# A change to a kernel

A Trainium2 kernel in raw Bass. Each change is traced through the code before it is run; then its result is given, and at the end why.

## The inputs

From the reference program:

~~~python
kernel_name = 'mk_prb_d2_jaxref_r4_91a37f'
~~~

The reference program's inputs, by name, type and shape:

~~~text
L0_attn_x: float32 [1, 4096, 256]
L0_attn_Wq: float32 [1024, 256]
L0_attn_Wk: float32 [1024, 256]
L0_attn_Wv: float32 [1024, 256]
L0_attn_Wo: float32 [256, 1024]
L0_attn_Wg: float32 [16, 256]
L0_attn_Wb: float32 [16, 256]
L0_attn_cq_w: float32 [1024, 1, 4]
L0_attn_cq_b: float32 [1024]
L0_attn_ck_w: float32 [1024, 1, 4]
L0_attn_ck_b: float32 [1024]
L0_attn_cv_w: float32 [1024, 1, 4]
L0_attn_cv_b: float32 [1024]
L0_ffn_router_w: float32 [16, 256]
L0_ffn_router_bias: float32 [16]
L0_ffn_up_proj: float32 [16, 256, 128]
L0_ffn_gate_proj: float32 [16, 256, 128]
L0_ffn_down_proj: float32 [16, 128, 256]
L0_ffn_sh_gate: float32 [256, 256]
L0_ffn_sh_up: float32 [256, 256]
L0_ffn_sh_down: float32 [256, 256]
L1_attn_Wq: float32 [256, 256]
L1_attn_bq: float32 [256]
L1_attn_Wk: float32 [256, 256]
L1_attn_bk: float32 [256]
L1_attn_Wv: float32 [256, 256]
L1_attn_bv: float32 [256]
L1_attn_Wo: float32 [256, 256]
L1_attn_bo: float32 [256]
L1_ffn_router_prob: float32 [4, 512, 4]
L1_ffn_norm_w: float32 [256]
L1_ffn_norm_b: float32 [256]
L1_ffn_q_w: float32 [256, 256]
L1_ffn_q_b: float32 [256]
L1_ffn_k_w: float32 [256, 256]
L1_ffn_k_b: float32 [256]
L1_ffn_v_w: float32 [256, 256]
L1_ffn_v_b: float32 [256]
L1_ffn_o_w: float32 [256, 256]
L1_ffn_o_b: float32 [256]
~~~

## The kernel

This version passes the check below. Parts that the changes do not touch are left out, as marked.

~~~python
from contextlib import ExitStack
import numpy as np
import concourse.bass as bass
from concourse import mybir
F32 = mybir.dt.float32
F16 = mybir.dt.float16
U32 = mybir.dt.uint32
ALU = mybir.AluOpType
ACT = mybir.ActivationFunctionType
AX = mybir.AxisListType
P = 128
T = 4096
D = 256
KC = D // P
NT = T // P
BLK = 512
NB = T // BLK
H0, KD = 16, 64
NPAIR = H0 * KD // P
C = 64
# ... lines 21 to 24 left out
NE, HID = 16, 128
# ... lines 26 to 30 left out
HF = 8
DF = D // HF
EX = 4
EPS = 1e-5
QK_SCALE = 32.0
SCORE_SCALE = D ** -0.5 / QK_SCALE ** 2
CONST_COLS = {}
def shape_constants():
    p = np.arange(P)
    half, s = p // C, p % C
# ... lines 41 to 72 left out
    at = 0
# ... lines 74 to 81 left out
def spread(ap, shape):
    return ap.to_broadcast(shape)
def looped(nc, eng, count):
    return nc.Fori(0, count, engines=[eng.engine], hint_back_edge=True)
def wait_apart(eng, g, *waits):
    values = [eng.to_reg(value) for _, value in waits]
    eng.wait_ge(g.const_in, 16)
    for (sem, _), value in zip(waits, values):
        eng.wait_ge(sem, value)
def wait_each(eng, *waits):
    for sem, value in waits:
        eng.wait_ge(sem, value)
def phase_norm_router(nc, g, ctx):
    def sb(name, shape, dt=F32):
        return ctx.enter_context(nc.sbuf_tensor(name, shape, dt))
    def ps(name, shape):
        return ctx.enter_context(nc.psum_tensor(name, shape, F32))
    sems = []
    def sem(name):
        sems.append(ctx.enter_context(nc.semaphore(name)))
        return sems[-1]
# ... lines 103 to 111 left out
    GATES = 2 * NPAIR
# ... lines 113 to 123 left out
    both = sb("both", [P, NT, NE])
# ... lines 125 to 154 left out
    xt_d, stage_d, kept_d, lin_d, z_d = (sem(s) for s in ("xt_d", "stage_d", "kept_d", "lin_d", "z_d"))
# ... lines 156 to 158 left out
        sem(s) for s in ("tile_sum_d", "tile_sum_s", "sum_before_d", "n_tok_d", "n_tok_s", "above_d", "n_tile_d", "n_tile_b_d"))
    last_tile_d, last_tile_s, done_by_d, owner_d, owner_s, slot_mm, picked_d, slot_d, slot_s = (
        sem(s) for s in ("last_tile_d", "last_tile_s", "done_by_d", "owner_d", "owner_s", "slot_mm", "picked_d", "slot_d", "slot_s"))
# ... lines 162 to 192 left out
    def _(dve):
# ... lines 194 to 202 left out
        def normalise(i, odd, uses):
            dve.wait_ge(rstd_d, i + 1)
            if not isinstance(uses, int) or uses > 0:
                dve.wait_ge(rows_out[odd], uses * 16)
            for r in range(G):
                v.tensor_scalar(xn[:, odd, r, :], x_all[:, bass.ds(i * G + r, 1), :].rearrange("p a d -> p (a d)"),
                                mean_var[:, r, 0:1], rstd[:, r:r + 1], ALU.subtract, ALU.mult).then_inc(xn_d, 1)
# ... lines 210 to 302 left out
        po = nc.gpsimd
# ... lines 304 to 319 left out
    def _(act):
        a = nc.scalar
        def stage(i, odd):
# ... lines 323 to 331 left out
            for q in range(P // C):
                for h in range(2):
                    at = NE + h * GATES
# ... lines 335 to 356 left out
        te = nc.tensor
# ... lines 358 to 405 left out
def phase_projections(nc, g, ctx):
    def sb(name, shape, dt=F32):
        return ctx.enter_context(nc.sbuf_tensor(name, shape, dt))
    sems = []
    def sem(name):
        sems.append(ctx.enter_context(nc.semaphore(name)))
        return sems[-1]
# ... lines 413 to 415 left out
    RING = 4
# ... lines 417 to 434 left out
    conv_in, scaled, cleared, zero_d, tiny_d, slots_out = sem("conv_in"), sem("scaled"), sem("cleared"), sem("zero"), sem("tiny"), sem("slots_out")
# ... lines 436 to 470 left out
        te = nc.tensor
# ... lines 472 to 562 left out
        po = nc.gpsimd
# ... lines 564 to 566 left out
def phase_delta(nc, g, ctx):
    def sb(name, shape, dt=F32):
        return ctx.enter_context(nc.sbuf_tensor(name, shape, dt))
    def ps(name, banks=1):
        return ctx.enter_context(nc.psum_tensor(name, [P, NPAIR, banks * C], F32))
    sems = []
    def sem(name):
        sems.append(ctx.enter_context(nc.semaphore("d_" + name)))
        return sems[-1]
# ... lines 576 to 594 left out
    both = [sb(f"both{x}", [P, NPAIR, 2 * C]) for x in range(2)]
# ... lines 596 to 609 left out
    p_o, p_u, p_kq = ps("pd_o"), ps("pd_u"), ps("pd_kq", 2)
# ... lines 611 to 615 left out
    wo_in, cleared = sem("wo_in"), sem("cleared")
    old_d, res_d, ress_d, w_d, u_d, o_d, ocp_d = (sem(s) for s in ("old", "res", "ress", "w", "u", "o", "ocp"))
# ... lines 618 to 622 left out
    first_d, turn_d, step_d, last_d, upmm_d, up_d = (sem2(s) for s in ("first", "turn", "step", "last", "upmm", "up"))
# ... lines 624 to 656 left out
        for it in range(-2, LAST + 1):
# ... lines 658 to 660 left out
    def _(sp):
        def load_sums(dst, n, swapped, done):
            for x in range(2):
                for h in range(2):
                    half = 1 - h if swapped else h
# ... lines 666 to 704 left out
    def _(pe):
        te = nc.tensor
        def product(p, h, out, to, lhs, rhs, start=True, stop=True, shared=False):
# ... lines 708 to 730 left out
        def keys(n, x):
# ... lines 732 to 1139 left out
        po = nc.gpsimd
# ... lines 1141 to 1221 left out
def phase_experts(nc, g, ctx):
    def sb(name, shape, dt=F32):
        return ctx.enter_context(nc.sbuf_tensor(name, shape, dt))
    sems = []
    def sem(name):
        sems.append(ctx.enter_context(nc.semaphore("e_" + name)))
        return sems[-1]
    RING = 8
    LEAD = RING - 2
    SUB = BLK // P
# ... lines 1232 to 1241 left out
    banks = [ctx.enter_context(nc.psum_tensor(f"e_bank{n}", [P, BLK], F32)) for n in range(8)]
# ... lines 1243 to 1249 left out
        sem(n) for n in ("xt", "xtc", "gu", "tanh", "silu", "glu", "ht", "htc", "dn", "y"))
# ... lines 1251 to 1280 left out
        te = nc.tensor
# ... lines 1282 to 1370 left out
    def _(dve):
# ... lines 1372 to 1392 left out
        def one(x, gu, h, dn):
            if gu is not None:
                act_n = act_h[:, gu % 2, :]
                dve.wait_ge(tanh_d, gu + 1)
                v.scalar_tensor_tensor(act_n, act_n, 1.0, p_gu[gu % 2][:, 0:HID], ALU.add, ALU.mult).then_inc(silu_d, 1)
# ... lines 1398 to 1400 left out
                v.tensor_tensor(hidden[:, gu % 2, :], act_n, p_gu[gu % 2][:, HID:2 * HID], ALU.mult).then_inc(glu_d, 1)
# ... lines 1402 to 1407 left out
def phase_second_norm(nc, g, ctx):
    def sb(name, shape, dt=F32):
        return ctx.enter_context(nc.sbuf_tensor(name, shape, dt))
    def ps(name):
        return ctx.enter_context(nc.psum_tensor(name, [P, 512], F32))
    sems = []
    def sem(name):
        sems.append(ctx.enter_context(nc.semaphore("s_" + name)))
        return sems[-1]
# ... lines 1417 to 1425 left out
    base = sb("base", [P, 2, D])
# ... lines 1427 to 1449 left out
    zeros = sb("zeros", [P, BLK], F16)
# ... lines 1451 to 1453 left out
    cleared = sem("cleared")
    x_d = [sem(f"x_in{r}") for r in range(2)]
    routed_in = [sem(f"routed_in{r}") for r in range(2)]
    half_d, routed_d, x1_d, st1_d, mv1_d, ve1_d, rs1_d, xn1_d, st2_d, mv2_d, ve2_d, rs2_d, z_d = (
        sem(n) for n in ("half", "routed", "x1", "st1", "mv1", "ve1", "rs1", "xn1", "st2", "mv2", "ve2", "rs2", "z"))
    xnt_d, xns_d, zt_d, zs_d, kv_d, q_d, qk_d, v_d = (sem(n) for n in ("xnt", "xns", "zt", "zs", "kv", "q", "qk", "v"))
    kpre_d, vone_d, kmin_d, kexp_d, kf_d, sum_d, acc_d, qmin_d, qmax_d, qexp_d, qf_d = (
        sem(n) for n in ("kpre", "vone", "kmin", "kexp", "kf", "sum", "acc", "qmin", "qmax", "qexp", "qf"))
    f_d, hi_d, rest_d, lo_d, vout_d, base_d = (sem(n) for n in ("f", "hi", "rest", "lo", "vout", "base"))
# ... lines 1463 to 1466 left out
    TILES = NT // EX
# ... lines 1468 to 1473 left out
    def steps(engine, one):
        def fixed(s):
            return Tile(s, s % 2, s // 2) if 0 <= s < NT else None
        for s in range(4):
            one(fixed(s + 1), fixed(s), fixed(s - 1), fixed(s - 2), fixed(s - 3))
        with looped(nc, engine, NT // 2 - 3) as i:
# ... lines 1480 to 1482 left out
        for s in range(NT - 2, NT + 3):
            one(fixed(s + 1), fixed(s), fixed(s - 1), fixed(s - 2), fixed(s - 3))
    block = ctx.enter_context(nc.Block())
    @block.sync
    def _(sp):
        rows = "(c p) n -> p c n"
        for dst, src in ((kv_w[:], g.given["lin_kv_t"].rearrange(rows, p=P)), (q_w[:], g.given["lin_q_t"].rearrange(rows, p=P)),
                         (qk_w[:], g.given["nest_qk_t"].rearrange(rows, p=P)), (v_w[:], g.given["nest_v_t"].rearrange(rows, p=P)),
                         (kv_b[:], g.given["lin_kv_b"].partition_broadcast(P)), (v_b[:], g.given["nest_v_b"].partition_broadcast(P)),
                         (q_b[:], g.given["lin_q_b"][:, :]), (qk_b[:], g.given["nest_qk_b"][:, :]), (norm_wb[:], g.given["norm_wb"][:, :, :])):
            sp.dma_start(dst, src).then_inc(w_in, 16)
        sp.wait_ge(cleared, 3)
        for n in (0, 1, NQK, NQK + 1):
            sp.dma_start(g.parts_d[n, :, T:], zeros[:]).then_inc(pad_out, 16)
        def load(n):
            sp.wait_ge(half_d, n.free)
            sp.dma_start(x_in[:, n.r, :], g.given["x"][bass.ds(n.t * P, P), :]).then_inc(x_d[n.r], 16)
        def one(ahead, a, b, c, d):
            if ahead is not None:
                load(ahead)
            if b is not None:
                wait_apart(sp, g, (base_d, b.t + 1))
                sp.dma_start(g.base_d[bass.ds(b.t * P, P), :], base[:, b.r, :]).then_inc(base_out[b.r], 16)
            if d is not None:
                wait_apart(sp, g, (qf_d, d.t + 1))
                sp.dma_start(g.lin_q_d[:, :, bass.ds(d.t * P, P)].rearrange("c p t -> p c t"), q_feat[:, d.r]).then_inc(q_out[d.r], 16)
                wait_apart(sp, g, (lo_d, d.t + 1))
                sp.dma_start(g.parts_d[:, :, bass.ds(d.t * P, P)].rearrange("n p t -> p n t"),
# ... lines 1511 to 1514 left out
        for r in range(2):
            sp.wait_ge(base_out[r], 16 * NT // 2)
            sp.wait_ge(q_out[r], 16 * NT // 2)
            sp.wait_ge(parts_out[r], 16 * NT // 2)
    @block.gpsimd
    def _(pool):
# ... lines 1521 to 1527 stand in the diff
                pool.wait_ge(x1_d, t - 1)
            for k in range(TOPK):
                po.indirect_dma_start(share[:, r, k, :], None, g.y_d[:, :], bass.IndirectOffsetOnAxis(ap=g.slot[:, t, k:k + 1], axis=0)
                                      ).then_inc(routed_in[r], 16)
        fetch(0)
        def root(a, n, mv_d, ve_d, rs_d, used_d):
            r = a.r
            wait_apart(pool, g, (used_d, a.free), (mv_d, a.t + 1))
            po.tensor_scalar(var_eps[:, r, n:n + 1], mean_var[:, r, n, 1:2], EPS, None, ALU.add).then_inc(ve_d, 1)
            pool.wait_ge(ve_d, a.t + 1)
            po.tensor_tensor(rstd[:, r, n:n + 1], var_eps[:, r, n:n + 1], g.minus_half[:], ALU.pow).then_inc(rs_d, 1)
        def add_base(a):
            pool.wait_ge(base_out[a.r], a.uses * 16)
            pool.wait_ge(xn1_d, a.t + 1)
            po.tensor_tensor(base[:, a.r, :], x1[:, a.r, :], xn1[:, a.r, :], ALU.add).then_inc(base_d, 1)
        def query_features(c):
# ... lines 1544 to 1546 left out
            po.tensor_tensor(q_feat[:, c.r], q_max[:, c.r], q_min[:, c.r], ALU.add).then_inc(qf_d, 1)
# ... lines 1548 to 1551 left out
        for s in range(NT + 3):
            a, c, d = (Tile(t, t % 2, t // 2) if 0 <= t < NT else None for t in (s, s - 2, s - 3))
            if s + 1 < NT:
# ... lines 1555 to 1565 left out
    def _(pe):
        te = nc.tensor
# ... lines 1568 to 1607 left out
        def sums(d):
# ... lines 1609 to 1613 left out
            last.then_inc(sum_d, 1)
# ... lines 1615 to 1626 left out
    def _(act):
        a_ = nc.scalar
        act.wait_ge(ready, READY)
        def key_exp(n):
            act.wait_ge(kmin_d, n.t + 1)
            a_.activation(k_min[:, n.r, :], k_min[:, n.r, :], ACT.Exp).then_inc(kexp_d, 1)
        def query_exp(n):
            act.wait_ge(qmin_d, n.t * KC + KC)
            a_.activation(q_min[:, n.r], q_min[:, n.r], ACT.Exp).then_inc(qexp_d, 1)
        def keep_turned(b):
# ... lines 1637 to 1639 left out
            a_.activation(xn1_t[:, r], p_xn[:, 0:D].rearrange("p (c t) -> p c t", c=KC), ACT.Copy).then_inc(xns_d, 1)
            wait_apart(act, g, (qk_d, b.free), (zt_d, t + 1))
            for c in range(KC):
                last = a_.activation(z_t[:, r, c, :], p_z[:, c * P:(c + 1) * P], ACT.Identity,
                                     bias=norm_t[:, 1, c, bass.ds(t, 1)], scale=norm_t[:, 0, c, bass.ds(t, 1)])
            last.then_inc(zs_d, 1)
        def high(n):
# ... lines 1647 to 1654 left out
            a_.activation(qk_parts[:, r, 0], qk_f[:, r], ACT.Copy).then_inc(hi_d, 1)
        def low(d):
            act.wait_ge(rest_d, d.t + 1)
            a_.activation(qk_parts[:, d.r, 1], qk_rest[:, d.r], ACT.Copy).then_inc(lo_d, 1)
# ... lines 1659 to 1671 left out
    def _(dve):
        v = nc.vector
        dve.wait_ge(w_in, 16 * LOADS)
        dve.wait_ge(cleared, 3)
        keep = g.c("keep").rearrange("p (c e) -> p c e", c=KC)
        for n in range(2):
            for c in range(KC):
                for e in range(EX):
                    v.tensor_scalar(norm_t[:, n, c, e * TILES:(e + 1) * TILES], spread(keep[:, c, e:e + 1], [P, TILES]),
                                    norm_wb[:, c, n:n + 1], None, ALU.mult).then_inc(ready, 1)
        v.tensor_scalar(qk_b[:], qk_b[:], QK_SCALE, None, ALU.mult).then_inc(ready, 1)
        v.memset(g.kv_sum[:], 0.0).then_inc(acc_d, 1)
        def residual(a):
# ... lines 1685 to 1687 left out
            v.tensor_tensor(x1[:, r, :], x_in[:, r, :], g.attn_tok[:, bass.ds(t, 1), :].rearrange("p a d -> p (a d)"), ALU.add).then_inc(half_d, 1)
            dve.wait_ge(routed_in[r], a.uses * 32 + 32)
            for k, (done, ready) in enumerate(((half_d, routed_d), (routed_d, x1_d))):
                dve.wait_ge(done, t + 1)
                v.scalar_tensor_tensor(x1[:, r, :], share[:, r, k, :], g.weight[:, bass.ds(t, 1), k], x1[:, r, :], ALU.mult, ALU.add).then_inc(ready, 1)
# ... lines 1693 to 1696 left out
        def normed(a):
# ... lines 1698 to 1700 left out
            v.tensor_scalar(xn1[:, r, :], x1[:, r, :], mean_var[:, r, 0, 0:1], rstd[:, r, 0:1], ALU.subtract, ALU.mult).then_inc(xn1_d, 1)
# ... lines 1702 to 1705 left out
        def nested(a):
# ... lines 1707 to 1709 left out
            v.tensor_scalar(z[:, r, :], xn1[:, r, :], mean_var[:, r, 1, 0:1], rstd[:, r, 1:2], ALU.subtract, ALU.mult).then_inc(z_d, 1)
        def keys_values(n):
            t, r = n.t, n.r
            dve.wait_ge(sum_d, n.free)
            dve.wait_ge(kf_d, n.free)
            dve.wait_ge(kv_d, t + 1)
            v.tensor_tensor(k_pre[:, r, :], p_kv[:, 0:D], kv_b[:, 0:D], ALU.add).then_inc(kpre_d, 1)
            v.tensor_tensor(v_ones[:, r, :, 0:P], p_kv[:, D:].rearrange("p (c t) -> p c t", c=KC),
                            kv_b[:, D:].rearrange("p (c t) -> p c t", c=KC), ALU.add).then_inc(vone_d, 1)
            dve.wait_ge(kpre_d, t + 1)
            v.tensor_scalar(k_min[:, r, :], k_pre[:, r, :], 0.0, None, ALU.min).then_inc(kmin_d, 1)
        def queries(n):
# ... lines 1722 to 1724 left out
            for c in range(KC):
                v.tensor_scalar(q_min[:, r, c, :], p_q[:, c * P:(c + 1) * P], q_b[:, c:c + 1], 0.0, ALU.add, ALU.min).then_inc(qmin_d, 1)
                v.tensor_scalar(q_max[:, r, c, :], p_q[:, c * P:(c + 1) * P], q_b[:, c:c + 1], 0.0, ALU.add, ALU.max).then_inc(qmax_d, 1)
            dve.wait_ge(kexp_d, t + 1)
            v.scalar_tensor_tensor(k_feat[:, r, :], k_pre[:, r, :], 0.0, k_min[:, r, :], ALU.max, ALU.add).then_inc(kf_d, 1)
# ... lines 1730 to 1736 stand in the diff
            t = d.t
            dve.wait_ge(acc_d, t + 1)
            dve.wait_ge(sum_d, t + 1)
            v.tensor_tensor(g.kv_sum[:].rearrange("p c n -> p (c n)"), g.kv_sum[:].rearrange("p c n -> p (c n)"),
                            p_sum[:, 0:KC * (P + 1)], ALU.add).then_inc(acc_d, 1)
        def one(ahead, a, b, c, d):
# ... lines 1743 to 1750 left out
            if c is not None:
                queries(c)
            if a is not None:
                nested(a)
            if c is not None:
                values(c)
        steps(dve, one)
def phase_attention(nc, g, ctx):
    def sb(name, shape, dt=F32):
        return ctx.enter_context(nc.sbuf_tensor(name, shape, dt))
    sems = []
    def sem(name):
        sems.append(ctx.enter_context(nc.semaphore("a_" + name)))
        return sems[-1]
    HP = HF // 2
    NKT = T // P
    KB = T // BLK
    SUB = BLK // P
    ROW = 3 * DF
# ... lines 1770 to 1777 stand in the diff
    ROW_AT = (ROW, ROW - DF)
# ... lines 1779 to 1821 stand in the diff
    READY = 3 * NB + sum(D >> (b * EX // NB) < D for b in range(NB)) + 2 * KC
    g.used_sems = sems
    def place(h):
        return h // (HF // KC), (h % (HF // KC)) * DF
    def blocks(engine, one):
# ... lines 1827 to 1832 stand in the diff
    def max_step(k):
        hh, rest = divmod(k, NMAX // 2)
        return (hh,) + divmod(rest, KB)
    block = ctx.enter_context(nc.Block())
    @block.sync
    def _(sp):
        def load_queries(b, p):
            for hh in range(2):
                c, at = place(2 * p + hh)
                for n, part in enumerate((0, 0, 1)):
                    sp.dma_start(queries[n * DF:(n + 1) * DF, p, hh, :],
                                 g.parts_d[part * 2 * KC + c, at:at + DF, bass.ds(b * BLK, BLK)]).then_inc(q_in[p], 16)
        for p in range(HP):
            load_queries(0, p)
            for h in (2 * p, 2 * p + 1):
                c, at = place(h)
                for n, part in enumerate((0, 1, 0)):
                    sp.dma_start(keys[n * DF:(n + 1) * DF, h, :], g.parts_d[part * 2 * KC + KC + c, at:at + DF, 0:T]).then_inc(keys_in[p], 16)
# ... lines 1851 to 1857 stand in the diff
            sp.dma_start(g.out[bass.ds(b * BLK, BLK), :].rearrange("(s p) d -> p s d", p=P), out[:]).then_inc(out_out, 16)
        def one(b, before):
# ... lines 1860 to 1866 stand in the diff
                        store(before)
                    sp.wait_ge(out_d, b * SUB)
                    sp.dma_start(base[:], g.base_d[bass.ds(b * BLK, BLK), :].rearrange("(s p) d -> p s d", p=P)).then_inc(base_in, 16)
        blocks(sp, one)
        store(NB - 1)
        sp.wait_ge(out_out, 16 * NB)
    @block.gpsimd
    def _(pool):
        po = nc.gpsimd
        po.tensor_copy(eye_h[:], g.c("eye")).then_inc(cleared, 1)
        po.memset(nest_ob[:], 0.0).then_inc(cleared, 1)
        pool.wait_ge(cleared, 2)
        po.memset(keys[ROW:KR, :, :], MAX_ROW).then_inc(cleared, 1)
        pool.wait_ge(w_in, 64)
        pool.wait_ge(cleared, 3)
        keep = g.c("keep").rearrange("p (c e) -> p c e", c=KC)
        for b in range(NB):
            e = b * EX // NB
            m = D >> e
            for c in range(KC):
                po.tensor_scalar(nest_ob[:, c, b, 0:m], nest_o[:, c, 0:m], keep[:, c, e:e + 1], None, ALU.mult).then_inc(ready, 1)
            po.tensor_tensor(bias_b[:, b, 0:m], bias[:, 0:m], nest_b[:, 0:m], ALU.add).then_inc(ready, 1)
            if m < D:
                po.tensor_copy(bias_b[:, b, m:], bias[:, m:]).then_inc(ready, 1)
        for c in range(KC):
            po.tensor_tensor(kv_block[:, c, :], g.kv_sum[:, c, 0:P], g.c("head_block"), ALU.mult).then_inc(ready, 1)
            po.tensor_scalar(ks_block[:, c, :], g.c("head_block"), g.kv_sum[:, c, P:], None, ALU.mult).then_inc(ready, 1)
        pool.wait_ge(ready, READY)
        def normalise(n, p):
# ... lines 1896 to 1916 stand in the diff
    def _(pe):
        te = nc.tensor
        def max_product(n, p, k):
            hh, sub, kb = max_step(k)
            if k >= 2 or not isinstance(n, int) or n > 0:
                pe.wait_ge(red_d, n * NMAX + (k - 1))
            for x in range(2):
                at = sub * P + x * HALF
                last = te.matmul(p_m[k % 2][x * HALF:(x + 1) * HALF, :], queries[0:ROW, p, hh, at:at + HALF],
                                 keys[0:ROW, 2 * p + hh, kb * BLK:(kb + 1) * BLK], start=True, stop=True)
            last.then_inc(mm_d, 1)
        def max_rows(n):
            wait_apart(pe, g, (neg_d, n + 1))
            for hh in range(2):
                for sub in range(SUB):
# ... lines 1932 to 1953 stand in the diff
            last.then_inc(fin_d, 1)
        pe.wait_ge(q_in[0], 16 * LOADS)
        pe.wait_ge(keys_in[0], 16 * LOADS)
        for k in range(NMAX):
            max_product(0, 0, k)
        pe.wait_ge(cleared, 3)
        max_rows(0)
        pe.wait_ge(q_in[1], 16 * LOADS)
        pe.wait_ge(keys_in[1], 16 * LOADS)
        for k in range(EARLY):
            max_product(1, 1, k)
# ... lines 1965 to 1993 stand in the diff
                        c = DENS_AT.index(j)
                        if c == 0:
                            pe.wait_ge(ready, READY)
                            pe.wait_ge(lq_in, b * 16 + 16)
                            pe.wait_ge(out_d, b * SUB)
                        else:
                            pe.wait_ge(dene_d, b * KC + c)
                        te.matmul(p_f[:], ks_block[:, c, :], lin_q[:, c, :], start=True, stop=True).then_inc(dens_d, 1)
                    if p == 3 and j in NUMS_AT:
                        c = NUMS_AT.index(j)
                        pe.wait_ge(dene_d, b * KC + KC)
                        pe.wait_ge(lin_d, b * KC + c)
                        te.matmul(p_f[:], kv_block[:, c, :], lin_q[:, c, :], start=True, stop=True).then_inc(nums_d, 1)
                    if j == NKT - 2:
                        if p == 0 and before is not None:
                            pe.wait_ge(out_d, b * SUB)
                        if p == 1:
                            pe.wait_ge(dene_d, b * KC + KC)
                        if p == 3:
# ... lines 2013 to 2020 stand in the diff
    def _(act):
        a = nc.scalar
        def copy_rows(n, p):
            act.wait_ge(row_d, n + 1)
# ... lines 2025 to 2050 stand in the diff
        def max_reduce(n, k):
            hh, sub, kb = max_step(k)
            dve.wait_ge(mm_d, n * NMAX + (k + 1))
            v.tensor_reduce(part_max[:, hh * SUB + sub, kb:kb + 1], p_m[k % 2][:], AX.X, ALU.max).then_inc(red_d, 1)
        def max_end(n):
            dve.wait_ge(row_d, n)
            dve.wait_ge(red_d, n * NMAX + NMAX)
            v.tensor_reduce(row_max[:], part_max[:], AX.X, ALU.max).then_inc(max_d, 1)
            dve.wait_ge(max_d, n + 1)
# ... lines 2060 to 2070 stand in the diff
                dve.wait_ge(out_out, b * 16)
            dve.wait_ge(fin_d, b * SUB + (s + 1))
            v.tensor_tensor(out[:, s, :], p_f[:, 0:D], base[:, s, :], ALU.add).then_inc(out_d, 1)
        for k in range(NMAX):
            max_reduce(0, k)
        max_end(0)
        for k in range(EARLY):
            max_reduce(1, k)
# ... lines 2079 to 2099 stand in the diff
                        c = DENS_AT.index(j - 1)
                        if c == 0:
                            dve.wait_ge(lin_d, b * KC)
                        dve.wait_ge(dens_d, b * KC + (c + 1))
                        v.tensor_scalar(den[:, c, :], p_f[:], 1e-6, None, ALU.add).then_inc(dene_d, 1)
                    if p in (1, 2) and j >= DENR_AT and j % 2 == 1:
                        c, i = p - 1, (j - DENR_AT) // 2
                        dve.wait_ge(dene_d, b * KC + (c + 1))
                        piece = den[:, c, i * PW:(i + 1) * PW]
                        v.reciprocal(piece, piece).then_inc(denr_d, 1)
                    if p == 3 and j - 1 in NUMS_AT:
                        c = NUMS_AT.index(j - 1)
                        if c == 0:
# ... lines 2113 to 2122 stand in the diff
            add_base(NB - 1, s)
def clear_semaphores(nc, g):
    runs = []
    for num in sorted(sem.num for sem in g.used_sems):
        if runs and num == runs[-1][1]:
            runs[-1][1] = num + 1
        else:
            runs.append([num, num + 1])
    for start, end in runs:
        nc.gpsimd.sem_clear(range(start, end))
def build(nc, shapes):
    g = Shared()
    g.given = {name: nc.dram_tensor(name, shape, F32, kind="ExternalInput").ap() for name, shape in shapes.items()}
    g.const_d = g.given["constants"]
# ... lines 2137 to 2142 left out
    g.parts_d = nc.dram_tensor("parts_d", (2 * 2 * KC, P, T + BLK), F16, kind="Internal").ap()
    g.lin_q_d = nc.dram_tensor("lin_q_d", (KC, P, T), F32, kind="Internal").ap()
    g.base_d = nc.dram_tensor("base_d", (T, D), F32, kind="Internal").ap()
    with ExitStack() as whole:
        def sb(name, shape, dt=F32):
            return whole.enter_context(nc.sbuf_tensor(name, shape, dt))
        until_norm = whole.enter_context(ExitStack())
        g.xn_t = until_norm.enter_context(nc.sbuf_tensor("xn_t_all", [P, KC, T], F32, side="right"))
# ... lines 2151 to 2155 left out
        g.slot = sb("slot", [P, NT, TOPK], U32)
        g.weight = sb("weight", [P, NT, TOPK])
        g.owner = sb("owner", [P, SLOT_TILES], U32)
        g.proj_in = whole.enter_context(nc.semaphore("proj_in"))
        g.experts_in = whole.enter_context(nc.semaphore("experts_in"))
        g.const_in = whole.enter_context(nc.semaphore("const_in"))
        rows = "(c p) n -> p c n"
        with ExitStack() as until_sum:
            def sb3(name, shape):
                return until_sum.enter_context(nc.sbuf_tensor(name, shape, F32))
# ... lines 2166 to 2168 left out
            g.expert_loads = [(g.sh_gate_sb[:], g.given["sh_gate_t"].rearrange(rows, p=P)), (g.sh_up_sb[:], g.given["sh_up_t"].rearrange(rows, p=P)),
                              (g.sh_down_sb[:], g.given["sh_down_t"].rearrange(rows, p=P))]
            with nc.sbuf_tensor("proj_w_sb", [P, 3, KC, H0 * KD], F32) as g.proj_w_sb:
                g.proj_loads = [(g.proj_w_sb[:, n], g.given[w].rearrange(rows, p=P)) for n, w in enumerate(("wk_t", "wq_t", "wv_t"))]
# ... lines 2173 to 2177 left out
                clear_semaphores(nc, g)
            g.attn_tok = until_norm.enter_context(nc.sbuf_tensor("attn_tok", [P, NT, D], F32, side="right"))
            with ExitStack() as ctx:
                phase_delta(nc, g, ctx)
            clear_semaphores(nc, g)
# ... lines 2183 to 2189 stand in the diff
        until_norm.close()
        with ExitStack() as ctx:
            phase_attention(nc, g, ctx)
INPUTS = {}
def lay_out(inputs):
# ... lines 2195 to 2213 left out
    out["lin_o_b"] = a["L1_attn_bo"]
# ... lines 2215 to 2220 left out
    out["nest_o_b"] = a["L1_ffn_o_b"]
# ... lines 2222 to 2230 left out
~~~

## The check

Each version is built for the chip and then run in the instruction-level simulator with its race detector on. The run must end, and the outputs must be finite and agree with the reference within bounds. A version can fail by a data race, a semaphore race, a deadlock, NaN or inf, wrong values, a read of memory that it has not written, or a refusal by the build. The simulator fills memory that was never written with NaN and refuses most reads of bytes that still belong to an earlier tile. The race detector takes semaphore waits and drains, with what follows from them, as order. Queue order serves between TensorE's matmuls and transposes, except in the row-tile case below; on another engine it does not order a compute instruction's write after an earlier compute instruction's read, whatever the distance. It also counts as data races, when nothing orders them, two engines on one PSUM bank and 32-partition quadrant, reads included; two matmuls from different row tiles of one tiling mode into one bank and quadrant; and two Pool instructions in which different Q7 cores both read or both write the same 16 partitions, the cores being counted from each operand's start partition. A wait on an engine's compute instruction covers its earlier compute instructions. Most reads of SBUF or PSUM bytes last written under another tensor's name are refused, padding included.

## Change 1, to the kernel above

~~~diff
--- before.py
+++ after.py
@@ -1521,7 +1521,7 @@
         po = nc.gpsimd
         po.memset(zeros[:], 0.0).then_inc(cleared, 1)
         po.memset(v_ones[:], 1.0).then_inc(cleared, 1)
-        po.memset(g.v_one[:], 1.0).then_inc(cleared, 1)
+        po.memset(g.one_v[:], 1.0).then_inc(cleared, 1)
         def fetch(t):
             r = t % 2
             if t >= 2:
@@ -1730,7 +1730,7 @@
         def values(n):
             t = n.t
             dve.wait_ge(v_d, t + 1)
-            v.tensor_tensor(g.v_one[:, bass.ds(t, 1), :, 0:3:2, :].rearrange("p a n h d -> p (a n) h d"),
+            v.tensor_tensor(g.v_one[:, bass.ds(t, 1)].rearrange("p a n h d -> p (a n) h d"),
                             p_v[:, 0:D].rearrange("p (n h d) -> p n h d", h=2, d=DF), v_b[:].rearrange("p (n h d) -> p n h d", h=2, d=DF),
                             ALU.add).then_inc(vout_d, 1)
         def sums(d):
@@ -1770,8 +1770,6 @@
     KR = ROW + 1
     VW = 2 * DF
     HALF = P // 2
-    NUM = (slice(0, DF), slice(3 * DF, P))
-    DEN = (slice(DF, 2 * DF), slice(2 * DF, 3 * DF))
     NMAX = 2 * SUB * KB
     MAX_END = NKT - 3
     EARLY = NMAX - 2 * MAX_END
@@ -1779,43 +1777,52 @@
     PIECES = 8
     PW = BLK // PIECES
     MAX_ROW = 2.0 ** 15
-    FINAL_AT = (20, 22, 24, 26)
+    FINAL_AT = (22, 24, 26, 28)
+    RING = 4
+    UNITS = 2 * NKT
+    PAIRS = NKT // 2
+    QUADS = NKT // 4
+    BLOCK_UNITS = HP * UNITS
+    TAKE_AT, DEN_AT, INVERT_AT, NORMALISE_AFTER = 2, 3, 6, 9
     DENS_AT, DENR_AT = (1, 4), 2 * PIECES + 1
     NUMS_AT = (3, 7)
     keys = sb("keys", [P, HF, T], F16)
     queries = sb("queries", [P, HP, 2, BLK], F16)
     eye_h = sb("eye_h", [P, P], F16)
-    prob = sb("prob", [P, 2, 2, BLK])
+    prob = sb("prob", [P, RING, 2, BLK])
+    pair_sum = sb("pair_sum", [P, 2, 2, 2, BLK])
     part_max = sb("part_max", [P, 2 * SUB, KB])
     row_max = sb("row_max", [P, 2 * SUB])
     neg_max = sb("neg_max", [P, 2 * SUB], F16)
-    o_raw = sb("o_raw", [P, BLK])
-    o_inv = sb("o_inv", [P, BLK])
-    o_num = sb("o_num", [P, BLK])
+    o_odd = sb("o_odd", [HALF, BLK])
+    d_odd = sb("d_odd", [HALF, BLK])
+    d_all = sb("d_all", [HALF, BLK])
+    o_inv = sb("o_inv", [HALF, BLK])
+    o_num = sb("o_num", [HALF, BLK])
     attn = sb("attn", [P, KC, BLK])
     lin_q = sb("lin_q", [P, KC, BLK])
     kv_block = sb("kv_block", [P, KC, P])
     ks_block = sb("ks_block", [P, KC, P])
     den = sb("den", [P, KC, BLK])
-    lin = sb("lin", [P, KC, BLK])
     lin_o = sb("lin_o", [P, KC, D])
     nest_o = sb("nest_o", [P, KC, D])
     nest_ob = sb("nest_ob", [P, KC, NB, D])
-    bias = sb("bias", [P, D])
-    nest_b = sb("nest_b", [P, D])
     bias_b = sb("bias_b", [P, NB, D])
     base = sb("base_block", [P, SUB, D])
     out = sb("out_tile", [P, SUB, D])
-    p_s = [ctx.enter_context(nc.psum_tensor(f"p_s{n}", [P, 2, BLK], F32)) for n in range(2)]
+    bias, nest_b = out[:, 0, :], out[:, 1, :]
+    p_s = [ctx.enter_context(nc.psum_tensor(f"p_s{n}", [P, BLK], F32)) for n in range(3)]
     p_m = [ctx.enter_context(nc.psum_tensor(f"p_m{n}", [P, BLK], F32)) for n in range(2)]
     p_o = ctx.enter_context(nc.psum_tensor("p_o", [P, BLK], F32))
+    p_d = ctx.enter_context(nc.psum_tensor("p_d", [P, BLK], F32))
     p_f = ctx.enter_context(nc.psum_tensor("p_f", [P, BLK], F32))
     w_in, cleared, ready = sem("w_in"), sem("cleared"), sem("ready")
     keys_in = [sem(f"keys_in{n}") for n in range(HP)]
     q_in = [sem(f"q_in{n}") for n in range(HP)]
     s_d, exp_d, pv_d, mm_d, red_d, max_d, neg_d, row_d, rowc_d = (
         sem(n) for n in ("s", "exp", "pv", "mm", "red", "max", "neg", "row", "rowc"))
-    o_d, num_d, inv_d, attn_d = sem("o"), sem("num"), sem("inv"), sem("attn")
+    o_d, inv_d, attn_d = sem("o"), sem("inv"), sem("attn")
+    sum_d, den_d, odd_d, dodd_d, dall_d = (sem(n) for n in ("sum", "den", "odd", "dodd", "dall"))
     lq_in, base_in, dens_d, dene_d, denr_d, nums_d, lin_d, fin_d, bb_d, out_d, out_out = (
         sem(n) for n in ("lq_in", "base_in", "dens", "dene", "denr", "nums", "lin", "fin", "bb", "out", "out_out"))
     LOADS = 6
@@ -1827,6 +1834,16 @@
         one(0, None)
         with looped(nc, engine, NB - 1) as i:
             one(i + 1, i)
+    def bank_of(p, u):
+        at = p * UNITS + u
+        return 1 if at == BLOCK_UNITS - 1 else at % 3
+    def since(p, u):
+        at = p * UNITS + u
+        return {0: 4, 1: 2, 2: 4, BLOCK_UNITS - 1: 2}.get(at, 3)
+    def rows_of(side, hh):
+        return slice((2 * side + hh) * DF, (2 * side + hh + 1) * DF)
+    def before_pair(b, before, p):
+        return b * HP + (p - 1) if p > 0 else before * HP + (HP - 1) if before is not None else None
     def max_steps(j):
         start = EARLY + 2 * j if j < MAX_END else 2 * (j - MAX_END)
         return range(start, start + 2)
@@ -1851,7 +1868,7 @@
             if p == 0:
                 for dst, src in ((lin_o[:], g.given["lin_o_t"].rearrange("(c p) n -> p c n", p=P)),
                                  (nest_o[:], g.given["nest_o_t"].rearrange("(c p) n -> p c n", p=P)),
-                                 (bias[:], g.given["lin_o_b"].partition_broadcast(P)), (nest_b[:], g.given["nest_o_b"].partition_broadcast(P))):
+                                 (bias, g.given["lin_o_b"].partition_broadcast(P)), (nest_b, g.given["nest_o_b"].partition_broadcast(P))):
                     sp.dma_start(dst, src).then_inc(w_in, 16)
         def store(b):
             sp.wait_ge(out_d, b * SUB + SUB)
@@ -1860,7 +1877,7 @@
             sp.wait_ge(nums_d, b * KC)
             sp.dma_start(lin_q[:], g.lin_q_d[:, :, bass.ds(b * BLK, BLK)].rearrange("c p t -> p c t")).then_inc(lq_in, 16)
             for p in range(HP):
-                sp.wait_ge(s_d, (b * HP + p + 1) * NKT)
+                sp.wait_ge(s_d, (b * HP + p + 1) * UNITS)
                 load_queries(b + 1, p)
                 if p == 0:
                     if before is not None:
@@ -1896,21 +1913,30 @@
             for hh in range(2):
                 c, at = place(2 * p + hh)
                 pool.wait_ge(attn_d, n * 2 + hh)
-                pool.wait_ge(num_d, n * 2 + hh + 1)
+                pool.wait_ge(o_d, n + 1)
                 pool.wait_ge(inv_d, (n + 1) * PIECES)
-                po.tensor_tensor(attn[at:at + DF, c, :], o_num[DEN[hh], :], o_inv[DEN[hh], :], ALU.mult).then_inc(attn_d, 1)
+                po.tensor_tensor(attn[at:at + DF, c, :], o_num[rows_of(0, hh), :], o_inv[rows_of(0, hh), :], ALU.mult).then_inc(attn_d, 1)
+            pool.wait_ge(attn_d, n * 2 + 2)
+        def add_pair(n, w, first):
+            pool.wait_ge(exp_d, n * UNITS + 4 * w + 4)
+            if not first or w >= 4:
+                pool.wait_ge(den_d, n * QUADS + (w // 2 - 1))
+            at = 2 * w % RING
+            po.tensor_tensor(pair_sum[:, w // 2 % 2, w % 2], prob[:, at], prob[:, at + 1], ALU.add).then_inc(sum_d, 1)
         def one(b, before):
             for p in range(HP):
-                if p == 0:
-                    if before is not None:
-                        normalise(before * HP + (HP - 1), HP - 1)
-                    pool.wait_ge(attn_d, b * HF)
-                    pool.wait_ge(base_in, b * 16 + 16)
-                    po.tensor_tensor(base[:], base[:], spread(bias_b[:, bass.ds(b, 1), :], [P, SUB, D]), ALU.add).then_inc(bb_d, 1)
-                    pool.wait_ge(bb_d, b + 1)
-                    pool.wait_ge(fin_d, b * SUB)
-                else:
-                    normalise(b * HP + (p - 1), p - 1)
+                n = b * HP + p
+                done = before_pair(b, before, p)
+                for w in range(PAIRS):
+                    add_pair(n, w, done is None)
+                    if w == NORMALISE_AFTER:
+                        if p == 1:
+                            pool.wait_ge(fin_d, b * SUB)
+                        if done is not None:
+                            normalise(done, (p - 1) % HP)
+                        if p == 2:
+                            pool.wait_ge(base_in, b * 16 + 16)
+                            po.tensor_tensor(base[:], base[:], spread(bias_b[:, bass.ds(b, 1), :], [P, SUB, D]), ALU.add).then_inc(bb_d, 1)
         blocks(pool, one)
         normalise(NB * HP - 1, HP - 1)
     @block.tensor
@@ -1932,22 +1958,29 @@
                     last = te.matmul(p_f[ROW_AT[hh]:ROW_AT[hh] + 1, sub * P:(sub + 1) * P], neg_max[:, hh * SUB + sub:hh * SUB + sub + 1], eye_h[:],
                                      start=True, stop=True)
             last.then_inc(row_d, 1)
-        def values(n, p, j, hh):
-            if hh == 0:
-                if j == 0:
-                    pe.wait_ge(o_d, n)
-                pe.wait_ge(exp_d, n * NKT + (j + 1))
-            product = te.matmul(p_o[64 * hh:64 * hh + VW, :], g.v_one[:, j, p, hh:hh + 2, :].rearrange("p a d -> p (a d)"), prob[:, j % 2, hh, :],
-                                start=j == 0, stop=j == NKT - 1)
-            if hh == 1:
-                product.then_inc(pv_d, 1)
+        def values(n, p, w):
+            if w == 0:
+                pe.wait_ge(o_d, n)
+            for side in range(2):
+                for hh in range(2):
+                    j = 2 * w + side
+                    product = te.matmul(p_o[rows_of(side, hh), :], g.v_one[:, j, p, hh, :], prob[:, j % RING, hh, :], start=w == 0, stop=w == PAIRS - 1)
+            product.then_inc(pv_d, 1)
+        def denominators(n, q):
+            if q == 0:
+                pe.wait_ge(dall_d, n)
+            pe.wait_ge(sum_d, n * PAIRS + 2 * q + 2)
+            for side in range(2):
+                for hh in range(2):
+                    product = te.matmul(p_d[rows_of(side, hh), :], g.one_v[:], pair_sum[:, q % 2, side, hh, :], start=q == 0, stop=q == QUADS - 1)
+            product.then_inc(den_d, 1)
         def final(b, s):
             if s == 0:
                 pe.wait_ge(lin_d, b * KC + KC)
                 pe.wait_ge(attn_d, b * HF + HF)
             pe.wait_ge(out_d, b * SUB + s)
             for c in range(KC):
-                te.matmul(p_f[:, 0:D], lin[:, c, s * P:(s + 1) * P], lin_o[:, c, :], start=c == 0, stop=False)
+                te.matmul(p_f[:, 0:D], den[:, c, s * P:(s + 1) * P], lin_o[:, c, :], start=c == 0, stop=False)
             for c in range(KC):
                 last = te.matmul(p_f[:, 0:D], attn[:, c, s * P:(s + 1) * P], nest_ob[:, c, bass.ds(b, 1), :].rearrange("p a d -> p (a d)"),
                                  start=False, stop=c == KC - 1)
@@ -1965,29 +1998,36 @@
         def one(b, before):
             for p in range(HP):
                 n = b * HP + p
+                done = before_pair(b, before, p)
                 nxt = (p + 1) % HP
                 nxt2 = (p + 2) % HP
                 pe.wait_ge(rowc_d, n * 2 + 2)
                 for j in range(NKT):
-                    pe.wait_ge(exp_d, n * NKT + (j - 1) if before is not None or p > 0 or j > 0 else 0)
+                    if before is not None or p > 0 or j > 0:
+                        pe.wait_ge(exp_d, n * UNITS + max(2 * j + hh - since(p, 2 * j + hh) + 1 for hh in range(2)))
                     for hh in range(2):
+                        u = 2 * j + hh
                         for x in range(2):
                             at = j * P + x * HALF
-                            last = te.matmul(p_s[j % 2][x * HALF:(x + 1) * HALF, hh, :], keys[0:KR, 2 * p + hh, at:at + HALF], queries[0:KR, p, hh, :],
+                            last = te.matmul(p_s[bank_of(p, u)][x * HALF:(x + 1) * HALF, :], keys[0:KR, 2 * p + hh, at:at + HALF], queries[0:KR, p, hh, :],
                                              start=True, stop=True)
-                    last.then_inc(s_d, 1)
+                        last.then_inc(s_d, 1)
                     if j == MAX_END:
                         pe.wait_ge(keys_in[nxt2], 16 * LOADS)
                         pe.wait_ge(q_in[nxt2], (b + 1) * (16 * LOADS) if p < HP - 2 else (b + 2) * (16 * LOADS))
-                    for k in max_steps(j):
+                    for half, k in enumerate(max_steps(j)):
                         max_product(n + 1 if j < MAX_END else n + 2, nxt if j < MAX_END else nxt2, k)
-                    for hh in range(2):
-                        if j > 0:
-                            values(n, p, j - 1, hh)
-                        elif p > 0:
-                            values(b * HP + (p - 1), p - 1, NKT - 1, hh)
-                        elif before is not None:
-                            values(before * HP + (HP - 1), HP - 1, NKT - 1, hh)
+                        if half == 0:
+                            if j % 4 == 3:
+                                values(n, p, j // 2 - 1)
+                            elif j % 4 == 1 and j > 1:
+                                values(n, p, j // 2 - 1)
+                            elif j == 1 and done is not None:
+                                values(done, (p - 1) % HP, PAIRS - 1)
+                            elif j % 4 == 2 and j > 2:
+                                denominators(n, j // 4 - 1)
+                            elif j == 2 and done is not None:
+                                denominators(done, QUADS - 1)
                     if p == 0 and before is not None and j in FINAL_AT:
                         final(before, FINAL_AT.index(j))
                     if p == 1 and j in DENS_AT:
@@ -2013,8 +2053,9 @@
                             pe.wait_ge(lin_d, b * KC + KC)
                         max_rows(n + 1)
         blocks(pe, one)
-        for hh in range(2):
-            values(NB * HP - 1, HP - 1, NKT - 1, hh)
+        pe.wait_ge(exp_d, NB * HP * UNITS)
+        values(NB * HP - 1, HP - 1, PAIRS - 1)
+        denominators(NB * HP - 1, QUADS - 1)
         for s in range(SUB):
             final(NB - 1, s)
     @block.scalar
@@ -2025,26 +2066,35 @@
             for hh in range(2):
                 a.activation(queries[ROW:KR, p, hh, :], p_f[ROW_AT[hh]:ROW_AT[hh] + 1, :], ACT.Copy).then_inc(rowc_d, 1)
         copy_rows(0, 0)
-        def take_nums(n):
-            act.wait_ge(attn_d, n * 2)
-            act.wait_ge(o_d, n + 1)
-            for hh in range(2):
-                a.activation(o_num[DEN[hh], :], o_raw[NUM[hh], :], ACT.Copy).then_inc(num_d, 1)
+        def take_odd(n):
+            act.wait_ge(o_d, n)
+            act.wait_ge(pv_d, n * PAIRS + PAIRS)
+            a.activation(o_odd[:], p_o[HALF:P, :], ACT.Copy).then_inc(odd_d, 1)
+        def take_odd_dens(n):
+            act.wait_ge(dall_d, n)
+            act.wait_ge(den_d, n * QUADS + QUADS)
+            a.activation(d_odd[:], p_d[HALF:P, :], ACT.Copy).then_inc(dodd_d, 1)
         def one(b, before):
             for p in range(HP):
                 n = b * HP + p
+                done = before_pair(b, before, p)
                 for j in range(NKT):
-                    act.wait_ge(pv_d, n * NKT + (j - 1) if before is not None or p > 0 or j > 0 else 0)
-                    act.wait_ge(s_d, n * NKT + (j + 1))
-                    a.activation(prob[:, j % 2], p_s[j % 2][:], ACT.Exp, scale=SCORE_SCALE).then_inc(exp_d, 1)
-                    if j == 1 and p > 0:
-                        take_nums(b * HP + (p - 1))
-                    elif j == 1 and before is not None:
-                        take_nums(before * HP + (HP - 1))
+                    if j % 2 == 0 and (done is not None or j >= RING):
+                        act.wait_ge(pv_d, n * PAIRS + (j // 2 - 1))
+                        act.wait_ge(sum_d, n * PAIRS + (j // 2 - 1))
+                    for hh in range(2):
+                        u = 2 * j + hh
+                        act.wait_ge(s_d, n * UNITS + (u + 1))
+                        a.activation(prob[:, j % RING, hh], p_s[bank_of(p, u)][:], ACT.Exp, scale=SCORE_SCALE).then_inc(exp_d, 1)
+                    if done is not None and j == TAKE_AT:
+                        take_odd(done)
+                    if done is not None and j == DEN_AT:
+                        take_odd_dens(done)
                     if j == NKT - 2:
                         copy_rows(n + 1, (p + 1) % HP)
         blocks(act, one)
-        take_nums(NB * HP - 1)
+        take_odd(NB * HP - 1)
+        take_odd_dens(NB * HP - 1)
     @block.vector
     def _(dve):
         v = nc.vector
@@ -2060,11 +2110,14 @@
             v.tensor_scalar(neg_max[:], row_max[:], -1.0 / MAX_ROW, None, ALU.mult).then_inc(neg_d, 1)
         def take(n):
             dve.wait_ge(attn_d, n * 2)
-            dve.wait_ge(pv_d, n * NKT + NKT)
-            v.tensor_copy(o_raw[:], p_o[:]).then_inc(o_d, 1)
+            dve.wait_ge(odd_d, n + 1)
+            v.tensor_tensor(o_num[:], p_o[0:HALF, :], o_odd[:], ALU.add).then_inc(o_d, 1)
+        def take_dens(n):
+            dve.wait_ge(dodd_d, n + 1)
+            v.tensor_tensor(d_all[:], p_d[0:HALF, :], d_odd[:], ALU.add).then_inc(dall_d, 1)
         def invert(n, i):
-            dve.wait_ge(o_d, n + 1)
-            v.reciprocal(o_inv[:, i * PW:(i + 1) * PW], o_raw[:, i * PW:(i + 1) * PW]).then_inc(inv_d, 1)
+            dve.wait_ge(dall_d, n + 1)
+            v.reciprocal(o_inv[:, i * PW:(i + 1) * PW], d_all[:, i * PW:(i + 1) * PW]).then_inc(inv_d, 1)
         def add_base(b, s):
             if s == 0:
                 dve.wait_ge(bb_d, b + 1)
@@ -2079,21 +2132,18 @@
         def one(b, before):
             for p in range(HP):
                 n = b * HP + p
-                if p > 0:
-                    done = b * HP + (p - 1)
-                elif before is not None:
-                    done = before * HP + (HP - 1)
-                else:
-                    done = None
+                done = before_pair(b, before, p)
                 for j in range(NKT):
                     if j == MAX_END:
                         max_end(n + 1)
                     for k in max_steps(j):
                         max_reduce(n + 1 if j < MAX_END else n + 2, k)
-                    if done is not None and j == 0:
+                    if done is not None and j == TAKE_AT:
                         take(done)
-                    if done is not None and j % 2 == 1 and j < 2 * PIECES:
-                        invert(done, j // 2)
+                    if done is not None and j == DEN_AT:
+                        take_dens(done)
+                    if done is not None and j % 2 == 0 and INVERT_AT <= j < INVERT_AT + 2 * PIECES:
+                        invert(done, (j - INVERT_AT) // 2)
                     if p == 0 and before is not None and j - 1 in FINAL_AT:
                         add_base(before, FINAL_AT.index(j - 1))
                     if p == 1 and j - 1 in DENS_AT:
@@ -2113,10 +2163,11 @@
                             dve.wait_ge(fin_d, b * SUB)
                             dve.wait_ge(denr_d, (b + 1) * (KC * PIECES))
                         dve.wait_ge(nums_d, b * KC + (c + 1))
-                        v.tensor_tensor(lin[:, c, :], p_f[:], den[:, c, :], ALU.mult).then_inc(lin_d, 1)
+                        v.tensor_tensor(den[:, c, :], p_f[:], den[:, c, :], ALU.mult).then_inc(lin_d, 1)
         blocks(dve, one)
         last = NB * HP - 1
         take(last)
+        take_dens(last)
         for i in range(PIECES):
             invert(last, i)
         for s in range(SUB):
@@ -2183,7 +2234,8 @@
             with ExitStack() as ctx:
                 phase_experts(nc, g, ctx)
             clear_semaphores(nc, g)
-        g.v_one = sb("v_one", [P, NT, HF // 2, 3, DF])
+        g.v_one = sb("v_one", [P, NT, HF // 2, 2, DF])
+        g.one_v = sb("one_v", [P, DF])
         g.kv_sum = sb("kv_sum", [P, KC, P + 1])
         with ExitStack() as ctx:
             phase_second_norm(nc, g, ctx)
~~~

### Trace

1. Hunks.
- `g.v_one` loses its ones column (3 to 2); new `g.one_v` [P, DF] is memset; DVE `values` writes all of `v_one[:, t]`.
- Constants: RING 4, UNITS 64, PAIRS 16, QUADS 8, BLOCK_UNITS 256. `prob` ring of 4, `pair_sum`, `o_odd`, `d_odd`, `d_all`; `lin` merged into `den`; `bias`, `nest_b` alias `out`. PSUM: `p_s` x3, new `p_d`. Semaphores sum, den, odd, dodd, dall.
- `bank_of`, `since`, `rows_of`, `before_pair`.
- SP: wait on `s_d` scaled by UNITS.
- Pool: `add_pair`, `normalise` at w == 9, base add at p == 2.
- PE: `values` per tile pair, `denominators`, one `s_d` per head.
- ACT: one exp per head, `take_odd`, `take_odd_dens`.
- DVE: `take`, `take_dens`, `invert`, product in place in `den`.

2. Space and legality. PSUM is 3+2+1+1+1 = 8 banks. SBUF per partition: `prob` +8 KiB, `pair_sum` +16, o buffers +4, `lin` -4, biases -2, `v_one` -16 KiB + 128 B. Net +6272 B; the remaining allocations are in omitted lines, so no total can be formed. The `values` and `denominators` outputs start at 0, 32, 64, 96 with K = 128: column tiles of one row tile. `take` has one PSUM input. Pool `normalise` reads two inputs with equal start partitions, 0 or 32. `cleared` still gets 3 increments, and `v_one` is now fully written by DVE.

3. Score banks. `at % 3` gives bank 0 for 252, 1 for 253, 2 for 254, and 255 is forced to 1. The previous user of unit 255 is 253 (distance 2). Unit 0 follows 252 (4), unit 1 follows 255 (2), unit 2 follows 254 (4), unit 3 follows 0 (3). All match `since`. Unit U needs exp_d >= U - since + 1. For n=0, j=1: max(-1, 1) = 1. j=2: 3. p=1, j=0: 64 + max(-2, -1) = 63. p=0, b=1, j=0: 256 + 0. General j: 2j-1, the first exp of tile j-1, whose score is already issued. No cycle arises.

4. Is `prob` complete when `values` reads it? At odd j, w = j//2-1 needs exp_d >= 4w+4 = 2j-2; the score wait gave 2j-1. At j=1 for `done`, the need is n*64 and the wait is n*64+1. The tail has `pe.wait_ge(exp_d, NB * HP * UNITS)`. Covered.

5. `prob` reuse. ACT at even j overwrites slots j%4 and j%4+1, last read as pair j/2-2, which needs pv_d and sum_d >= n*16 + j/2-1, as waited. That pair's `values` is issued at PE j-1. At j=0 the wait n*16-1 means w=14 of `done`, issued at j=31; at j=2, n*16 means w=15, issued at j=1. PE emits w=0..14 at j=3..31 plus one at j=1, 16 in total.

6. `pair_sum` reuse. `add_pair` for quad Q overwrites quad Q-2 and needs den_d >= Q-1 = n*8 + w//2-1, as waited. PE issues q at j=4q+6 (q=0..6) and q=7 at the next j=2. Pool w=4 waits for q=0 (j=6, needing sum_d >= 2). ACT at j=12 needs w=4. Pool w=0 waits for q=6 of `done` (j=30); w=2 for q=7 (j=2, needing w=15 of `done`). Each dependency points backwards.

7. `p_o` and `p_d` readers. `take_odd` at j=2 waits pv_d >= done*16+16 and o_d >= done; `take` waits odd_d; the next `values(n, 0)` at j=3 waits `o_d >= n`. DVE reaches `take` after reduces of j=2, which PE has issued. `take_odd_dens` at ACT j=3 needs PE j=2 and j=3 scores; `take_dens` follows; `denominators(n, 0)` at j=6 waits `dall_d >= n`. PE's score wait at j=4 needs only exp 7 (tile 3). Each quadrant has its own `start`, so the groups do not clear each other.

8. `o_num` overwrite. `take(done)` waits attn_d >= done*2, i.e. `normalise(done-1)`, run at w=9 of pair `done`. That wait closes `o_num`, and `o_inv` for the later `invert` instructions on the same queue.

9. `d_all` overwrite. `take_dens(n)` writes `d_all`, which `invert(n-1, i)` read earlier on DVE. Queue order does not order a write after a read there. Is there a chain? `normalise(n-1)` waits `inv_d >= n*PIECES` and increments attn_d; `take(n)` waits `attn_d >= n*2` and precedes `take_dens(n)`. The reads are complete by then.

10. `normalise` timing. Inverts run at j=6..20; Pool w=9 blocks until DVE j=20, which needs PE j=20 products, whose scores need exp 39. ACT at j=20 and 22 needs sum_d counts 9 and 10 (w=8, 9), both done before the block. Progress holds. `final(before, 0)` at j=22 waits attn_d >= before*8+8, from `normalise` at p=0, w=9, independent of PE j=22. `attn` rewrite at p=1 waits `fin_d >= b*SUB`; the next normalises follow it in queue. The closing `attn_d >= n*2+2` wait orders the following Pool instruction.

11. `den` in place. The product at p=3 waits denr_d and nums_d. `final(before)` reads `den` at p=0, j=22..28. The next write is the `tensor_scalar` at p=1, after `add_base(before, 3)` waited `fin_d` on DVE at j=29. The earlier in-place product is ordered by `dve.wait_ge(lin_d, b * KC)`.

12. `out` aliasing. Pool reads `bias`, `nest_b` at set-up, then `pool.wait_ge(ready, READY)`. `add_base(0, 0)` waits bb_d >= 1, incremented by Pool later. Same tensor name, so the reads are permitted.

13. Base add at p=2. `base` load b waits `out_d >= b*SUB`; the Pool add waits base_in; `add_base` waits bb_d. The dropped `pool.wait_ge(bb_d, b + 1)` ordered later Pool instructions. The next is `add_pair` w=10, with no wait on bb_d. Both cover 128 partitions from partition 0, so each core keeps its own 16 partitions. The preceding `normalise` is closed by the attn_d wait. After the last `add_pair`, the tail `normalise` (32 partitions, p=3, output at 64 and 96, inputs at 0 and 32) could place cores 0-1 on partitions 64-95 while the `add_pair` w=15 writes them with cores 4-5. Its wait o_d alone does not cover w=15, but `inv_d >= (n+1)*PIECES` follows dall, dodd, den and sum_d of w=15.

14. In-loop `normalise(done)` directly after `add_pair(n, 9)`. Its waits are attn_d, o_d >= done+1 and inv_d >= (done+1)*8. The last invert sits at DVE j=20, after reduces waiting on PE j=20 products, after exp_d >= 39 of pair n. That exp (tile 19, head 0) followed ACT's j=18 wait sum_d >= n*16+8, covering w=7 only. `add_pair` w=8 and w=9 are unordered against `normalise`. They write `pair_sum` partitions 64-95 with cores 4-5, while `normalise` for p-1=1 writes `attn[64:96]` with cores 0-1 counted from its start; even for done=0, hh=1 writes partitions 32-63 with cores 0-1 against cores 2-3, and reads 32-63 likewise. The removed `pool.wait_ge(attn_d, ...)` and `bb_d` waits kept such instructions apart before.

15. Weighing. Counts, banks and progress close; SBUF space is unknown. Step 14 matches the stated rule on different Q7 cores touching the same 16 partitions, first at b=0, p=1, w=9, on every schedule, provided the rule applies across tensors as worded. A data race is forecast.

Verdict before the run: it fails with a data race (chance of passing: 30 in 100).

### Result

The version failed with a data race.

~~~text
RaceCondition: Serialization hazard (Pool instruction with Q7 core 4 writing SBUF partitions 64-79 then Pool instruction with Q7 core 0 writing SBUF partitions 64-79): the earlier instruction is Pool instruction #1017 and engine Pool is only synchronized with Pool instructions through #1015 when the current instruction issues; two Q7 cores both reading, or both writing, the same 16 SBUF partitions at the same time can corrupt data and hang the Pool engine (seen on trn2 hardware). Make the Pool engine wait for the earlier instruction's completion before it issues the current one.
Earlier instruction:
I-35339 :  PL TensorTensor wait:S[a_den]>=19 out=[dt.float32@pair_sum_set+1024:[[4096, 128], [1, 1024]]] in=[dt.float32@prob_set+2048:[[4096, 128], [1, 1024]], dt.float32@prob_set+3072:[[4096, 128], [1, 1024]]] op=AluOpType.add  update:S[a_sum]++1
Current instruction:
I-35343 :  PL TensorTensor wait:S[a_inv]>=16 out=[dt.float32@attn_set+65536:[[1024, 32], [1, 512]]] in=[dt.float32@o_num_set:[[512, 32], [1, 512]], dt.float32@o_inv_set:[[512, 32], [1, 512]]] op=AluOpType.mult  update:S[a_attn]++1
~~~

## Trying a fix

Step 14 of the trace found it. Pool #1017 is `add_pair(2, 9, ...)` (`a_den` >= 19, `pair_sum` +1024); the current one is `normalise(1, 1)`, head 0 (`a_inv` >= 16, `attn` from partition 64). A wait for `sum_d` through w=9 must precede `normalise`.

~~~diff
--- before.py
+++ after.py
@@ -1934,4 +1934,5 @@
                             pool.wait_ge(fin_d, b * SUB)
                         if done is not None:
+                            pool.wait_ge(sum_d, n * PAIRS + (w + 1))
                             normalise(done, (p - 1) % HP)
                         if p == 2:
~~~

The tenth increment of `sum_d` in pair n comes from `add_pair` w=9, so the wait covers it and all earlier Pool instructions. That addition needs only what it already waited for, so no deadlock arises. Inside `normalise`, `attn_d` orders head 1 and what follows; the tail is ordered through `inv_d`. Remaining risk: a fault in later pairs or the looped blocks that the early stop hid, or wrong values. Chance of passing: 85 in 100.

The patched version passed the check.

The pass confirms that ordering `add_pair` w=9 before `normalise` removes the reported race, and that no second fault was hidden by it; the patched version was not run on a chip. The patch cures the fault. At p=1 and p=3 head 0 starts at partition 0, where the cores match, and `attn_d` covers head 1, so the wait gives up an overlap there that the rule allows. The tail, where `inv_d` already carries the order, needs no mending.

## Why change 1 failed

The deciding rule comes from the message: two Q7 cores must not both write, or both read, the same 16 partitions unordered. The message shows it across different tensors. By the check, the cores are counted from the start partition of each operand.

The kernel before the change had no `add_pair`; in its block loop, waits on `attn_d` and `bb_d` fenced every Pool neighbour.

The message reports corruption and hangs on trn2. The Trainium skill, "GPSIMD Engine Reference", agrees that consecutive Pool instructions are no barrier.

The trace in hindsight. The forecast was right. Step 14 decided it, with the correct cause and the correct w = 7 bound.

Step 14 is false in "even for done=0, hh=1 writes partitions 32-63 with cores 0-1 against cores 2-3" as a race: hh = 1 waits `attn_d >= n*2 + 1`, the completion of hh = 0, which covers the earlier `add_pair`. The same wait covers the reads of 32-63 that the step names. For done = 0, hh = 0 writes 0-31 with matching cores.

Step 15, "first at b=0, p=1, w=9", is therefore false; the first is p = 2.

Step 3's "General j: 2j-1" misses p = 3, j = 31: there `since` is 2 for unit 255 and the wait is 62 = 2j, both exps of tile 30. Their scores are already issued, so its conclusion stands.

The runs settle two doubts: the rule applies across tensors, and the SBUF total, which step 2 could not form from left-out lines, fits.

To carry over. When a change places Pool instructions near each other, compare the start partitions of their operands, reads with reads and writes with writes. Where different Q7 cores would serve the same 16 partitions, check that a wait before the later instruction, direct or by chain, or an explicit drain covers the earlier one on that very trip, even if the tensors differ.
